# A change to a kernel

A Trainium2 kernel in Tile. Each change is traced through the code before it is run; then its result is given, and at the end why.

## The kernel

This version passes the check below. Parts that the changes do not touch are left out, as marked.

~~~python
from contextlib import ExitStack
import numpy as np
import concourse.bass as bass
import concourse.tile as tile
from concourse import mybir
F32 = mybir.dt.float32
AF = mybir.ActivationFunctionType
ALU = mybir.AluOpType
AX = mybir.AxisListType
PSUM = bass.MemoryType.PSUM
B, N, D = 2, 1024, 128
T = B * N
SEG = 512
NSEG = T // SEG
PER_B = N // SEG
TT = SEG // 128
# ... lines 17 to 19 left out
NP = H // 2
# ... lines 21 to 28 left out
G0, GD = 16, 8
E = 8
F1 = 512
NREL = 255
NKT = N // 128
# ... lines 34 to 40 stand in the diff
C_B2 = C_LNB + DEPTH
C_B1 = C_B2 + DEPTH
C_C0 = C_B1 + DEPTH * 6
C_C1 = C_C0 + B
C_EB1 = C_C1 + B
# ... lines 46 to 49 left out
NTT = N // 128
NCONST = K_TAB + 4 * NTT * DH
class WindowStep:
    def __init__(self, layer, seg, first):
        self.layer, self.seg, self.first, self.start = layer, seg, first, seg % PER_B == 0
# ... lines 55 to 59 left out
        self.step, self.t, self.before = step, t, before
class Net:
# ... lines 62 to 75 left out
    def psum(self, es, name, singles, doubles):
        self.ps1 = None
        if singles:
            self.ps1 = es.enter_context(
                self.tc.tile_pool(name=f"{name}_ps1", bufs=singles, space=PSUM)
            )
        if doubles:
            self.ps2 = es.enter_context(
                self.tc.tile_pool(name=f"{name}_ps2", bufs=doubles, space=PSUM)
# ... lines 85 to 96 left out
    def get(self, pool, shape, tag, bufs=None):
        self.n += 1
        return pool.tile(shape, F32, tag=tag, name=f"{tag}{self.n}", bufs=bufs)
    def col(self, i, rows=128):
        return self.cols[:rows, i : i + 1]
    def transposed(self, parts):
        ps = self.bank()
        for i, part in enumerate(parts):
# ... lines 105 to 107 left out
    def turn_table_loads(self):
        home = self.ctx.enter_context(
            self.tc.tile_pool(name="rel_turned", bufs=1, space=bass.MemoryType.DRAM)
        )
        self.rel = home.tile([H, 512], F32, tag="rel", name="rel_turned")
# ... lines 113 to 119 left out
        return self.get(pool, [128, H, DH], tag, bufs=bufs).rearrange("p h d -> p (h d)")
# ... lines 121 to 124 left out
    def modulation(self, which, wm, s):
        nc = self.nc
        ps = self.bank()
        for j in range(6):
            nc.tensor.matmul(
                ps[:, j * B : (j + 1) * B], wm[:, j * D : (j + 1) * D], s, start=True, stop=True
            )
        mod = self.const.tile([128, 6, B], F32, tag=f"mod{which}", name=f"mod{which}")
        nc.vector.tensor_copy(mod.rearrange("p j b -> p (j b)"), ps[:, : 6 * B])
# ... lines 134 to 136 left out
    def clamped_gates(self, mod):
        nc = self.nc
        for j in (2, 5):
            g = mod[:, j]
            size = self.small([128, B], "gsize")
# ... lines 142 to 144 left out
            sign = self.small([128, B], "gsign")
            nc.vector.tensor_scalar(sign, g, 0.0, 2.0, ALU.is_ge, ALU.mult)
            nc.vector.scalar_tensor_tensor(g, sign, -1.0, size, ALU.add, ALU.mult)
    def recurrence_loads(self):
# ... lines 149 to 166 left out
        self.load_attention(self.steps[0])
        return wm, self.load_modulation(1)
    def silu(self):
        nc = self.nc
        c = self.cols[:, C_C0 : C_C0 + 2 * B]
        s = self.small([128, 2 * B], "silu")
# ... lines 173 to 175 left out
    def recurrence_weights(self):
# ... lines 177 to 188 left out
        for w, m in ((self.w_now, mix), (self.w_old, rest)):
            nc.gpsimd.tensor_tensor(
                w, self.w_sq[:, :4], m.unsqueeze(2).to_broadcast([128, 4, D]), ALU.mult
# ... lines 192 to 197 left out
    def centred_by_two(self, out, blocks, mv, rstd, less):
        for i in range(TT):
            src = blocks[:, i * 128 : (i + 1) * 128]
            if i % 2 == 0:
                self.nc.vector.tensor_scalar(
                    out[:, i], src, mv[:, i, 0:1], rstd[:, i : i + 1], ALU.subtract, ALU.mult
                )
            else:
                self.nc.scalar.activation(
                    out[:, i], src, AF.Identity, bias=less[:, i : i + 1], scale=rstd[:, i : i + 1]
# ... lines 208 to 216 left out
    def rec_h(self, s, xn):
        b, i = s // PER_B, s % PER_B
        ps = self.transposed([xn[:, k] for k in range(TT)])
# ... lines 220 to 226 left out
    def rec_mixed(self, ps, j, s):
        b, i = s // PER_B, s % PER_B
# ... lines 229 to 232 left out
        else:
            mm(ps[:, 1:], old, h[:, : SEG - 1], start=False, stop=False)
            mm(ps[:, 0:1], old, h[:, N - 1 :], start=False, stop=True)
    def banks(self, n):
        if self.ps1 is not None:
            return [self.bank() for _ in range(n)]
        ps = self.two()
        return [ps[:, i] for i in range(n)]
    def rec_keys(self, s):
        ps = self.banks(2)
# ... lines 243 to 246 left out
        (ps,) = self.banks(1)
# ... lines 248 to 251 left out
        self.nc.scalar.activation(kv, ps, AF.Identity, bias=self.col(C_BK))
    def rec_values(self, s, ps=None):
# ... lines 254 to 257 left out
    def rec_scanned(self, s):
        nc = self.nc
        b, i = s // PER_B, s % PER_B
        ps = kv = self.rec_ps.pop(s)
# ... lines 262 to 265 left out
        if i < PER_B - 1:
# ... lines 267 to 270 left out
        (ps,) = self.banks(1)
# ... lines 272 to 276 left out
        (ps,) = self.banks(1)
        self.rec_mixed(ps, 0, s)
        g = self.gate[s] = self.get(self.work, [128, SEG], tag, bufs=bufs)
        self.nc.scalar.activation(g, ps, AF.Sigmoid, bias=self.col(C_BG))
    def mean_matrices(self):
        nc = self.nc
        heads = self.ident.rearrange("p (g c) -> p g c", c=GD)
        own = self.small([128, G0], "own_head")
        nc.vector.tensor_reduce(own, heads, AX.X, ALU.add)
        nc.vector.tensor_scalar(
            self.head_mean.rearrange("p (g c) -> p g c", c=GD),
            own.unsqueeze(2).to_broadcast([128, G0, GD]),
# ... lines 289 to 292 left out
        nc.vector.tensor_tensor(self.less_head, self.ident, self.head_mean, ALU.subtract)
# ... lines 294 to 298 left out
        (ps,) = self.banks(1)
        nc.tensor.matmul(ps, self.less_head, self.rw[s], start=True, stop=True)
# ... lines 301 to 304 left out
        (ps,) = self.banks(1)
        nc.tensor.matmul(ps, mean, self.kv[s], start=True, stop=True)
        nc.scalar.activation(ps, ps, AF.Ln, bias=self.eps)
        nc.scalar.activation(ps, ps, AF.Exp, scale=-0.5)
# ... lines 309 to 313 left out
    def rec_residual(self, s):
        nc = self.nc
        b = s // PER_B
        (ps,) = self.banks(1)
# ... lines 318 to 321 left out
        nc.scalar.activation(x, ps, AF.Identity, bias=self.out_bias[:, b : b + 1])
    def rec_out(self, s):
        nc = self.nc
        b = s // PER_B
        (ps,) = self.banks(1)
# ... lines 327 to 329 left out
    def first_centred(self, s):
        nc = self.nc
        b = s // PER_B
        (ps,) = self.banks(1)
        nc.tensor.matmul(ps, self.less_all, self.x1[s], start=True, stop=True)
        nc.scalar.activation(self.kv[s], ps, AF.Square)
        nc.scalar.mul(self.rw[s], ps, self.mod0[:, 4, b : b + 1])
    def first_deviation(self, s):
        self.deviation_of(s, self.all_mean.to_broadcast([128, 128]))
    def first_scaled(self, s, st=None):
        nc = self.nc
        b = s // PER_B
# ... lines 342 to 352 left out
    def opening(self, es, tiles):
        nc = self.nc
        first, own, other, late = 0, 1, PER_B, PER_B + 1
        zero, one, two = tiles[:3]
# ... lines 357 to 366 left out
        self.h = [px[:, b * N : (b + 1) * N] for b in range(B)]
        self.rec_moments(first)
        self.rec_moments(own)
        self.rec_deviations(first)
        normed = self.rec_centred(first)
        self.mod0 = self.modulation(0, wm0, silu[:, :B])
        self.rec_deviations(own)
        self.rec_h(first, normed)
        normed = self.rec_centred(own)
        self.rec_h(own, normed)
        self.rec_moments(other)
        self.rec_deviations(other)
        normed_other = self.rec_centred(other)
        self.rec_moments(late)
        self.mean_matrices()
        self.rec_keys(first)
        self.rec_deviations(late)
        normed_late = self.rec_centred(late)
# ... lines 385 to 388 left out
        self.prepare_pads(self.steps[0])
# ... lines 390 to 413 left out
        self.steps[0].weights = self.loaded[0]
# ... lines 415 to 489 left out
    def plan_windows(self, es, depth=DEPTH):
        self.wp = es.enter_context(self.tc.tile_pool(name="win_w", bufs=1, side="left"))
        self.right = ExitStack()
        self.wp_right = self.right.enter_context(
            self.tc.tile_pool(name="win_w_right", bufs=1, side="right")
        )
        self.order = [b * PER_B + i for i in range(PER_B) for b in range(B)]
        self.rot = [None, None]
        self.steps = [
            WindowStep(layer, s, k == 0) for layer in range(depth) for k, s in enumerate(self.order)
        ]
# ... lines 501 to 507 left out
    def first_block(self):
        tc = self.tc
        with ExitStack() as es:
            self.work = es.enter_context(tc.tile_pool(name="win", bufs=2, side="left"))
            self.work_right = self.right.enter_context(
                tc.tile_pool(name="win_right", bufs=2, side="right")
            )
            self.x1, self.x2, self.inputs = {}, {}, {}
            tiles, at = [], {}
# ... lines 517 to 522 left out
            engines = {
# ... lines 524 to 535 left out
    def window_end(self, tiles):
        second, last = tiles[-2:]
# ... lines 538 to 541 left out
        for st in self.steps[-4:-2]:
# ... lines 543 to 596 left out
    def window_pipeline(self, tiles):
# ... lines 598 to 600 left out
        for n in range(len(tiles)):
            now, next_, after, third = (tile_at(n + i) for i in range(4))
            last, second, before = (tile_at(n - i) for i in range(1, 4))
# ... lines 604 to 701 left out
        ps = self.two()
# ... lines 703 to 718 left out
        st.weights, wv, self.wo = self.loaded
        ps = self.two()
# ... lines 721 to 760 left out
        st.y = self.inputs[st.layer, st.seg]
# ... lines 762 to 764 left out
        nc, work = self.nc, self.work_right
        before = None if st.start else self.step_of[st.layer, st.seg - 1]
# ... lines 767 to 774 left out
    def rotary(self, st, a):
        nc = self.nc
        if st.seg < PER_B:
            rot = self.rot[a] = self.get(self.work_right, [128, 2, TT, DH], f"rot{a}")
            t0 = (st.seg % PER_B) * TT
            half = DH // 2
            sc = self.scales[:, a, st.layer]
            for kind in range(2):
# ... lines 783 to 785 left out
                for lo, width, other in ((0, DH, 0),) if kind == 0 else ((0, half, half), (half, half, 0)):
                    nc.gpsimd.tensor_tensor(
                        rot[:, kind, :, lo : lo + width],
                        tab[:, :, lo : lo + width],
                        sc[:, other : other + width].unsqueeze(1).to_broadcast([128, TT, width]),
                        ALU.mult,
                    )
        st.rot[a] = self.rot[a]
    def projected(self, x, a, ps=None):
        self.n += 1
        if a == 0:
            x.qk, x.sq = [None, None], [None, None]
# ... lines 798 to 813 left out
    def rotated(self, x, a, ps):
# ... lines 815 to 818 left out
        dst = x.qk[a] = self.get(self.work_right, [128, H, DH], f"qk{a}", bufs=3)
        nc.vector.tensor_tensor(
            dst,
            ps.rearrange("p a (h d) -> p (a h) d", d=DH),
            cos.unsqueeze(1).to_broadcast([128, H, DH]),
# ... lines 824 to 826 left out
        nc.vector.tensor_tensor(
            x.turned,
            halves[:, :, ::-1],
            sin.rearrange("p (e d) -> p e d", e=2).unsqueeze(1).to_broadcast([128, H, 2, half]),
            ALU.mult,
        )
    def summed(self, x, a):
        self.nc.vector.tensor_reduce(x.ss[:, a], x.sq[a], AX.X, ALU.add)
    def added(self, x, a):
        self.nc.gpsimd.tensor_tensor(
            x.qk[a], x.qk[a], x.turned.rearrange("p h e d -> p h (e d)"), ALU.add
# ... lines 838 to 843 left out
    def scaled(self, x, a, engine):
        engine.tensor_tensor(
            x.qk[a], x.qk[a], x.inv[:, a].unsqueeze(2).to_broadcast([128, H, DH]), ALU.mult
# ... lines 847 to 854 left out
    def heads(self, x):
        nc = self.nc
        x.qT = self.get(self.work_right, [128, NP, 128], "qT", bufs=1)
        for a, dst in ((0, x.qT), (1, x.kT[:, :, WIN:])):
            ps = self.two()
            flat = x.qk[a].rearrange("p h d -> p (h d)")
# ... lines 861 to 872 left out
        ps = x.scores = self.two()
# ... lines 874 to 885 left out
    def biased(self, x):
        nc = self.nc
        m = K_MASK + (KEYS if x.step.start and x.t == 0 else 0)
        mask = self.fixed[:, m : m + KEYS].unsqueeze(1).to_broadcast([128, H, KEYS])
# ... lines 890 to 895 left out
    def less_maximum(self, x):
        self.nc.gpsimd.tensor_tensor(
            x.p, x.p, x.max.unsqueeze(2).to_broadcast([128, H, KEYS]), ALU.subtract
# ... lines 899 to 901 left out
    def normalized(self, x):
# ... lines 903 to 906 left out
        nc.gpsimd.tensor_tensor(
            x.p, x.p, den.unsqueeze(2).to_broadcast([128, H, KEYS]), ALU.mult
# ... lines 909 to 911 left out
        ps = self.two()
# ... lines 913 to 924 left out
    def mixed_tokens(self, x):
        nc = self.nc
        x.px = self.get(self.work, [128, 4, H, BLK], "px", bufs=1)
        pairs = x.mixed = [self.two() for _ in range(2)]
        for old in range(2):
            for blk in range(4):
                r = slice(blk * BLK, (blk + 1) * BLK)
                nc.tensor.matmul(
                    pairs[blk // 2][:, blk % 2].rearrange("p (h q) -> p h q", q=BLK),
# ... lines 934 to 972 left out
        ps = self.two()
# ... lines 974 to 977 left out
        st.xn = self.get(self.work, [128, TT, 128], "wn_xn", bufs=1)
# ... lines 979 to 981 left out
        st.rstd = self.rstd(st.moments)
        st.less = self.small([128, TT], "wn_less")
# ... lines 984 to 997 left out
        st.w1, st.w2 = self.glu_weights
        st.hn = self.get(self.work, [128, SEG], "xf", bufs=2)
        self.scaled_features(st.xn, st.hn, self.col(C_LNG + st.layer), self.col(C_LNB + st.layer))
        st.u = []
    def glu_hidden(self, st, j):
# ... lines 1003 to 1005 left out
        ps = self.two()
# ... lines 1007 to 1014 left out
        st.u.append(u)
    def glu_outputs(self, st):
        nc = self.nc
        ps = self.two()
        for j, (f0, fn) in enumerate(FF_CHUNKS):
# ... lines 1020 to 1025 left out
    def second_block_opened(self):
        nc, io, tc = self.nc, self.io, self.tc
        def pool(name, bufs):
            return self.right.enter_context(tc.tile_pool(name=name, bufs=bufs, side="right"))
        self.right = self.ctx.enter_context(ExitStack())
        self.mw, self.moe = pool("moe_w", 1), pool("moe", 2)
        self.pieces, self.routed, self.ew = [], {}, {}
        self.right = self.ctx.enter_context(ExitStack())
        self.aw, self.att = pool("att_w", 1), pool("att", 2)
# ... lines 1035 to 1038 left out
        self.ah = [self.get(self.att, [128, N], "ah") for _ in range(B)]
        self.aqk, self.av = {}, {}
        self.load_routing()
    def first_norms(self, i):
        self.norm_pieces(self.x2[i], self.ah[0][:, i * SEG : (i + 1) * SEG], 1, 0, 0)
# ... lines 1044 to 1047 left out
    def second_block(self):
        tc = self.tc
        ET = mybir.EngineType
        engines = {ET.PE, ET.DVE, ET.Activation}
        with ExitStack() as es:
            self.disp = es.enter_context(tc.tile_pool(name="dispatch", bufs=1, side="left"))
            self.homes = es.enter_context(
                tc.tile_pool(name="dispatch_dram", bufs=1, space=bass.MemoryType.DRAM)
            )
            self.dispatch_tables()
            self.choice, self.plan, self.share, self.gathered, self.early = {}, {}, {}, {}, {}
            self.heads_out = es.enter_context(tc.tile_pool(name="att_out", bufs=1, side="left"))
            with ExitStack() as at:
# ... lines 1061 to 1067 stand in the diff
            self.rows = es.enter_context(tc.tile_pool(name="moe_rows", bufs=2, side="left"))
            rest = es.enter_context(tc.tile_pool(name="moe_rest", bufs=2, side="left"))
            self.psh = es.enter_context(tc.tile_pool(name="moe_psh", bufs=3, space=PSUM))
            self.onehot = lambda: self.get(rest, [128, N], "onehot", bufs=2)
            with tc.manual_schedule(engines=engines | {ET.SP}):
                self.experts(rest)
    def next_piece(self):
        if self.pieces:
            self.pieces.pop(0)()
    def attention(self, work):
        nc = self.nc
        tiles = [(b, c, t) for b in range(B) for c in range(NP) for t in range(NKT)]
        probs, turned = {}, {}
        qk, v = self.aqk, self.av
        oT = {}
        for n in range(len(tiles) + 3):
# ... lines 1084 to 1086 left out
            if n < len(tiles):
                b, c, t = tiles[n]
                scores = self.attention_scores(qk[b, c], t)
                if t >= NKT - 2:
                    self.attention_biased(qk[b, c], scores, t)
                negs = self.attention_maxima(scores)
            if before:
                second = self.attention_transposes(work, before[1], nc.vector.tensor_copy)
                turned[n - 2] = first, second
            if n < len(tiles):
                probs[n] = self.attention_probs(work, scores, negs)
            if last:
                lb, lc, lt = tiles[n - 3]
                if lc == 0 and lt == 0:
                    oT[lb] = self.get(self.heads_out, [128, NP, N], "aoT", bufs=1)
                self.attention_outputs(v[lb, lc], oT[lb], lc, lt, last)
            self.next_piece()
            if n >= len(tiles):
                self.next_piece()
            if last and lc == NP - 1 and lt % TT == TT - 1:
# ... lines 1107 to 1112 stand in the diff
                    qk[coming] = self.attention_qk(*coming)
                else:
                    v[coming] = self.attention_v(*coming)
            if n < len(tiles) and (b, c, t) == (0, NP - 3, 0):
                for i in range(PER_B):
                    self.norm_pieces(self.x2[PER_B + i], self.ah[1][:, i * SEG : (i + 1) * SEG], 1, 0, 1)
    def attention_qk(self, b, c):
        nc, h = self.nc, self.ah[b]
        out = []
        for a, tag in ((0, "aq"), (1, "ak")):
            ps = self.two_banks()
            for i in range(PER_B):
# ... lines 1125 to 1131 left out
            t = self.get(self.att, [128, N], tag)
# ... lines 1133 to 1137 left out
            out.append(t)
        return *out, [self.relative_bias(2 * c + par) for par in range(2)]
    def attention_v(self, b, c):
        nc, h = self.nc, self.ah[b]
        ps = self.two_banks()
# ... lines 1143 to 1150 left out
        v = self.get(self.att, [128, NKT, 128], "av")
        nc.scalar.copy(v.rearrange("p (a t) d -> p a (t d)", a=2), ps)
        return v
    def relative_bias(self, head):
        nc = self.nc
        t = self.get(self.att, [128, 3 * 128], "abias", bufs=4)
# ... lines 1157 to 1165 stand in the diff
        tok = slice(t * 128, (t + 1) * 128)
        scores = [self.two_banks() for _ in range(2)]
        for j in range(2):
            for par in range(2):
# ... lines 1170 to 1174 left out
    def attention_biased(self, qk, scores, t):
        f0, width = (128, 256) if t == NKT - 1 else (128, 128)
        for ps, bias in zip(scores, qk[2]):
            first = ps[:, 0, 0:width]
            self.nc.vector.tensor_tensor(first, first, bias[:, f0 : f0 + width][:, ::-1], ALU.add)
    def attention_maxima(self, scores):
        negs = []
        for ps in scores:
            neg = self.small([128, 1], "a_neg")
            self.nc.vector.tensor_reduce(neg, ps, AX.XY, ALU.max, negate=True)
            negs.append(neg)
        return negs
    def attention_probs(self, work, scores, negs):
        nc = self.nc
        probs = []
        for ps, neg in zip(scores, negs):
            p = self.get(work, [128, N], "ap", bufs=6)
# ... lines 1192 to 1197 left out
            probs.append(p)
# ... lines 1199 to 1201 left out
        ps = self.two_banks()
# ... lines 1203 to 1218 left out
    def attention_projected(self, seg, oT):
        nc = self.nc
        b, i = seg // PER_B, seg % PER_B
        ps = self.bank()
# ... lines 1223 to 1226 left out
        self.x3 = self.get(self.stream, [128, SEG], "x", bufs=NSEG + 1)
        nc.vector.scalar_tensor_tensor(self.x3, ps, self.mod1[:, 2, b : b + 1], self.x2[seg], ALU.mult, ALU.add)
    def norm_pieces(self, src, out, scale, bias, b, keep=None, home=None):
        nc, mod, st = self.nc, self.mod1, {}
        def tokens():
            ps = self.transposed([src[:, i * 128 : (i + 1) * 128] for i in range(TT)])
            xn = st["xn"] = keep if keep is not None else self.get(self.moe, [128, TT, 128], "ln_xn", bufs=2)
            nc.scalar.copy(xn.rearrange("p i d -> p (i d)"), ps)
        def moments():
            mv = st["mv"] = self.small([128, TT, 2], "ln_mv")
            for i in range(TT):
                one = self.small([128, 6], "ln_st")
                nc.vector.bn_stats(one, st["xn"][:, i])
                nc.vector.bn_aggr(mv[:, i], one)
        def centred():
            rstd = self.small([128, TT], "ln_rstd")
            nc.scalar.activation(rstd, st["mv"][:, :, 1], AF.Ln, bias=self.eps)
            nc.scalar.activation(rstd, rstd, AF.Exp, scale=-0.5)
            less = self.small([128, TT], "ln_less")
            nc.gpsimd.tensor_tensor(less, st["mv"][:, :, 0], rstd, ALU.mult)
            nc.gpsimd.tensor_scalar(less, less, -1.0, 1.0, ALU.mult, ALU.mult)
            xc = st["xc"] = self.get(self.moe, [128, TT, 128], "ln_xc", bufs=2)
            for i in range(TT):
                nc.scalar.activation(
                    xc[:, i],
                    st["xn"][:, i],
                    AF.Identity,
                    bias=less[:, i : i + 1],
# ... lines 1255 to 1261 stand in the diff
                out, ps, AF.Identity, bias=mod[:, bias, b : b + 1], scale=mod[:, scale, b : b + 1]
            )
        self.pieces += [tokens, moments, centred, scaled]
    def load_routing(self):
# ... lines 1266 to 1270 left out
    def spread_gates(self):
        nc = self.nc
        self.gates = self.get(self.mw, [128, B, D], "gates")
        for b in range(B):
            ps = self.bank()
            nc.tensor.matmul(
                ps[:, :D],
                self.mod1[:, 5, b : b + 1].to_broadcast([128, 128]),
# ... lines 1279 to 1283 left out
    def dispatch_tables(self):
        nc, io = self.nc, self.io
        self.count = self.get(self.disp, [128, 128], "count")
# ... lines 1287 to 1289 left out
        self.firsts = self.get(self.disp, [128, ROWS + 1], "firsts")
        nc.gpsimd.iota(
            self.firsts, [[128, ROWS + 1]], base=0, channel_multiplier=0, allow_small_or_imprecise_dtypes=True
        )
        self.pair = self.get(self.disp, [128, 2 * NKT], "pair")
        nc.gpsimd.iota(
            self.pair, [[128, 2 * NKT]], base=1, channel_multiplier=1, allow_small_or_imprecise_dtypes=True
        )
        self.spare = self.get(self.disp, [128, ROWS], "spare")
        nc.gpsimd.iota(
            self.spare,
            [[128, ROWS]],
            base=2 * N + 1,
# ... lines 1303 to 1305 left out
        self.ones = self.get(self.disp, [128, 128], "ones")
        nc.gpsimd.memset(self.ones, 1.0)
        self.earlier = self.get(self.disp, [128, 128], "earlier")
        nc.vector.tensor_scalar(self.earlier, self.count, self.pair[:, 0:1], 0.0, ALU.subtract, ALU.is_ge)
        def home(name, shape):
            return self.homes.tile(shape, F32, tag=name, name=name)
        self.table = home("expert_rows", [E, 128, EW])
# ... lines 1313 to 1315 left out
                out=self.table[e, :, F1 : 2 * F1].rearrange("p (c d) -> p c d", d=D),
                in_=io["ew2"][e].rearrange("(c p) d -> p c d", p=128),
            )
        nc.sync.dma_start(
# ... lines 1320 to 1351 stand in the diff
        def moments():
            nc.vector.tensor_copy(tokens.rearrange("p i d -> p (i d)"), st["ps"])
            mv = st["mv"] = self.small([128, TT, 2], "ln_mv")
            for i in range(TT):
                one = self.small([128, 6], "ln_st")
                nc.vector.bn_stats(one, tokens[:, i])
                nc.vector.bn_aggr(mv[:, i], one)
        def deviations():
            rstd = st["rstd"] = self.small([128, TT], "ln_rstd")
            nc.scalar.activation(rstd, st["mv"][:, :, 1], AF.Ln, bias=self.eps)
            nc.scalar.activation(rstd, rstd, AF.Exp, scale=-0.5)
        def centred():
            rstd, less = st["rstd"], self.small([128, TT], "ln_less")
            nc.vector.scalar_tensor_tensor(less, st["mv"][:, :, 0], -1.0, rstd, ALU.mult, ALU.mult)
            xc = st["xc"] = self.get(self.moe, [128, TT, 128], "ln_xc", bufs=2)
            for i in range(TT):
# ... lines 1368 to 1374 stand in the diff
        return dict(turned=turned, moments=moments, deviations=deviations, centred=centred, scaled=scaled)
    def dispatch(self, b):
        nc, st = self.nc, {}
        sel, cw = self.choice[b]
        pool = self.disp
        def get(shape, name, dtype=F32):
            self.n += 1
            return pool.tile(shape, dtype, tag=name, name=f"{name}{self.n}", bufs=1)
        def summed():
# ... lines 1384 to 1387 left out
        def counted():
            ps = st["ps"] = self.bank()
            flat = [x.rearrange("p t e -> p (t e)") for x in (sel, st["upto"])]
            nc.tensor.matmul(ps[:, : NKT * E], self.earlier, flat[0], start=True, stop=False)
# ... lines 1392 to 1396 left out
        def placed():
            ps = st["ps"]
            over = get([128, E, NKT], "over")
            nc.vector.tensor_tensor(
                over,
                ps[:, NKT * E : NKT * E + E].unsqueeze(2).to_broadcast([128, E, NKT]),
                self.firsts[:, :NKT].unsqueeze(1).to_broadcast([128, E, NKT]),
# ... lines 1404 to 1409 left out
            nc.vector.tensor_tensor(below, tri, used.unsqueeze(1).to_broadcast([128, E, E]), ALU.mult)
            first = get([128, E], "first")
            nc.vector.tensor_reduce(first, below, AX.X, ALU.add)
            own = st["own"] = get([128, NKT, E], "own")
            nc.vector.scalar_tensor_tensor(
                own,
                first.unsqueeze(1).to_broadcast([128, NKT, E]),
# ... lines 1417 to 1419 left out
                ALU.add,
            )
            nc.vector.tensor_tensor(own, own, sel, ALU.mult)
            slot = st["slot"] = get([128, 2, NKT], "slot")
# ... lines 1424 to 1429 stand in the diff
            nc.vector.tensor_tensor(
                done,
                end.unsqueeze(1).to_broadcast([128, ROWS, E]),
                self.count[:, :ROWS].unsqueeze(2).to_broadcast([128, ROWS, E]),
                ALU.is_le,
            )
            ended = get([128, ROWS], "ended")
            nc.vector.tensor_reduce(ended, done, AX.X, ALU.add)
# ... lines 1438 to 1443 stand in the diff
            nc.vector.tensor_tensor(
                past,
                slot.unsqueeze(2).to_broadcast([128, 2 * NKT, ROWS + 1]),
                self.firsts.unsqueeze(1).to_broadcast([128, 2 * NKT, ROWS + 1]),
                ALU.is_ge,
            )
            row = get([128, 2 * NKT], "row")
            nc.vector.tensor_reduce(row, past[:, :, 1:], AX.X, ALU.add)
            place = st["place"] = get([128, 2 * NKT], "place")
            nc.vector.scalar_tensor_tensor(place, row, -128.0, slot, ALU.mult, ALU.add)
            ids = st["ids"] = get([128, 2 * NKT, ROWS], "ids")
            nc.vector.tensor_tensor(ids, past[:, :, :ROWS], past[:, :, 1:], ALU.subtract)
            pair = self.pair.unsqueeze(2).to_broadcast([128, 2 * NKT, ROWS])
            nc.vector.tensor_tensor(ids, ids, pair, ALU.mult)
        def hot(c):
            h = self.onehot().rearrange("p (t f) -> p t f", f=128)
            nc.vector.tensor_tensor(
                h,
                st["place"][:, c * NKT : (c + 1) * NKT].unsqueeze(2).to_broadcast([128, NKT, 128]),
                self.count.unsqueeze(1).to_broadcast([128, NKT, 128]),
# ... lines 1464 to 1466 left out
        def listed():
            ps = st["list"] = self.bank()
            for i in range(2 * NKT):
                nc.tensor.matmul(
                    ps[:, :ROWS],
                    st["hot", i // NKT][:, i % NKT],
                    st["ids"][:, i],
                    start=i == 0,
                    stop=i == 2 * NKT - 1,
# ... lines 1476 to 1492 stand in the diff
            nc.vector.tensor_tensor(
                own, own, slot[:, 1].unsqueeze(2).to_broadcast([128, NKT, E]), ALU.is_equal
            )
            nc.vector.tensor_tensor(own, own, cw, ALU.mult)
            nc.vector.tensor_reduce(share[:, 1], own, AX.X, ALU.add)
            nc.vector.tensor_tensor(own, cw, own, ALU.subtract)
            nc.vector.tensor_reduce(share[:, 0], own, AX.X, ALU.add)
            self.share[b] = share
        return dict(
# ... lines 1502 to 1507 stand in the diff
            listed=listed,
            numbered=numbered,
            shared=shared,
        )
    def routing(self, h, sel, cw):
        nc, work = self.nc, self.moe
# ... lines 1514 to 1525 left out
        def chosen():
            other = lg.unsqueeze(2).to_broadcast([128, TT, E, E])
            own = lg.unsqueeze(3).to_broadcast([128, TT, E, E])
            above = self.get(work, [128, TT, E, E], "above", bufs=1)
            nc.vector.tensor_tensor(above, other, own, ALU.is_gt)
            same = self.get(work, [128, TT, E, E], "same", bufs=1)
            nc.vector.tensor_tensor(same, other, own, ALU.is_equal)
            tri = self.fixed[:, K_TRI : K_TRI + E * E].unsqueeze(1).to_broadcast([128, TT, E * E])
# ... lines 1534 to 1538 left out
        def exponentials():
            mx = self.small([128, TT], "r_max")
            nc.vector.tensor_reduce(mx, lg, AX.X, ALU.max)
            nc.vector.tensor_tensor(cw, lg, mx.unsqueeze(2).to_broadcast([128, TT, E]), ALU.subtract)
            nc.scalar.activation(cw, cw, AF.Exp)
        def weights():
# ... lines 1545 to 1548 left out
            nc.vector.tensor_tensor(cw, cw, den.unsqueeze(2).to_broadcast([128, TT, E]), ALU.mult)
# ... lines 1550 to 1552 left out
        st = {}
# ... lines 1554 to 1564 left out
    def experts(self, work):
        order = [(b, j) for b in range(B) for j in range(ROWS)]
        feats, hidden, weights = {}, {}, dict(self.early)
        gathered, loads = self.gathered, len(self.early)
        norm, route = self.late
        slots = self.dispatch(1)
        steps = self.late_steps(work, norm, route, slots)
# ... lines 1572 to 1578 stand in the diff
                feats[n] = self.row_features(work, order[n][0], gathered.pop(order[n]))
            if 0 <= n - 2 < len(order):
                hidden[n - 2] = self.row_hidden(work, feats.pop(n - 2), weights[n - 2])
            if 0 <= n - 4 < len(order):
# ... lines 1583 to 1591 stand in the diff
    def late_steps(self, work, norm, route, slots):
        steps = {}
        def at(n, *what):
            steps.setdefault(n, []).extend(what)
        at(0, norm["turned"])
        at(1, norm["moments"])
        at(2, norm["deviations"])
        at(4, norm["centred"])
        at(5, norm["scaled"])
# ... lines 1601 to 1611 stand in the diff
        at(26, route["weights"], slots["shared"])
        for i in range(PER_B):
            acc = self.routed[PER_B + i][1] = self.get(work, [128, TT, D], "acc1", bufs=PER_B)
            turned, biases = self.bias_pieces(self.choice[1][1][:, i * TT : (i + 1) * TT], acc)
            at(27 + 3 * i, turned)
            at(28 + 3 * i, biases)
            at(29 + 3 * i, lambda i=i: self.token_base(work, PER_B + i))
        pairs = {}
        def load(t):
            pairs[t] = self.pairs_loaded(work, 0, t)
        for t in range(NKT):
            at(36 + t // 2, lambda t=t: load(t))
# ... lines 1624 to 1640 stand in the diff
            engines={mybir.EngineType.SP},
            min_val=0,
            max_val=E - 1,
            skip_runtime_bounds_check_because="the expert is clamped",
        )
        w = self.get(work, [128, EW], "row_w", bufs=bufs)
        nc.sync.dma_start(out=w, in_=self.table[bass.ds(e, 1)].rearrange("o p c -> (o p) c"))
        return w
    def row_features(self, work, b, x):
        nc = self.nc
        ps = self.bank()
# ... lines 1652 to 1660 left out
        ps = self.psh.tile([128, 512], F32, tag="hid", name=f"hid{self.n}")
# ... lines 1662 to 1674 left out
    def row_outputs(self, work, b, j, hid, w):
        nc = self.nc
        ps = self.bank()
        for c in range(F1 // 128):
            nc.tensor.matmul(
                ps[:, :D],
                hid[:, c],
                w[:, F1 + c * D : F1 + (c + 1) * D],
# ... lines 1683 to 1696 stand in the diff
        gate = self.gates[:, seg // PER_B].unsqueeze(1).to_broadcast([128, TT, D])
        nc.vector.tensor_tensor(acc, acc, gate, ALU.mult)
        nc.vector.tensor_tensor(acc, acc, tokens, ALU.add)
# ... lines 1700 to 1713 stand in the diff
        seg, i = b * PER_B + t // TT, t % TT
        acc = self.routed[seg][1]
        for c in range(2):
            nc.vector.scalar_tensor_tensor(
# ... lines 1718 to 1729 left out
def _shape_consts():
    f = np.float32
    c = np.zeros((128, NCONST), f)
# ... lines 1733 to 1743 left out
    t = np.arange(N, dtype=f)
# ... lines 1745 to 1747 left out
    power = ((t - f(N // 2)) / f(WIN // 2)).astype(f)
# ... lines 1749 to 1757 left out
def _layout(v):
# ... lines 1759 to 1763 left out
    b1 = np.zeros((DEPTH, 2, 3 * 128), z)
# ... lines 1765 to 1798 left out
def kernel(**inputs):
# ... lines 1800 to 1813 left out
    return r.results[0]["out_0"].reshape(B, N, D)
~~~

## The check

Each version is built for the chip and then run in the instruction-level simulator with its race detector on. The run must end, and the outputs must be finite and agree with the reference within bounds. A version can fail by a data race, a semaphore race, a deadlock, NaN or inf, wrong values, a read of memory that it has not written, or a refusal by the build. The simulator fills memory that was never written with NaN and refuses most reads of bytes that still belong to an earlier tile. Tile gives a tile its slot at its first write; tiles of one tag take their slots in the order in which the code first writes them, while other ready work may be reordered; a deadlock over slots is found when the kernel is built.

## Change 1, to the kernel above

~~~diff
--- before.py
+++ after.py
@@ -34,7 +34,6 @@
 NEG = -3e38
 ROWS = 2 * NKT + E - 1
 EW = 2 * F1 + F1 // 128
-GATHER = 13
 C_MG, C_MR, C_MK, C_MV, C_BG, C_BR, C_BK, C_BV, C_BO, C_W, C_U = range(11)
 C_LNG = 11
 C_LNB = C_LNG + DEPTH
@@ -1061,7 +1060,7 @@
                 self.psum(at, "two", 0, 4)
                 work = at.enter_context(tc.tile_pool(name="att_left", bufs=2, side="left"))
                 self.onehot = lambda: self.get(work, [128, N], "ap", bufs=6)
-                with tc.manual_schedule(engines=engines):
+                with tc.manual_schedule(engines=engines | {ET.Pool}):
                     self.attention(work)
             self.right.close()
             self.psum(es, "moe", 5, 0)
@@ -1107,6 +1106,10 @@
                 seg = lb * PER_B + lt // TT
                 self.attention_projected(seg, oT[lb])
                 self.expert_tokens(seg)
+            if n == 1:
+                self.biases_less(qk[0, 0])
+            if n < len(tiles) and t == 6 and n + NKT - t < len(tiles):
+                self.biases_less(qk[tiles[n + NKT - t][:2]])
             if n < len(tiles) and t in (3, 5) and n + NKT - t < len(tiles):
                 coming = tiles[n + NKT - t][:2]
                 if t == 3:
@@ -1157,9 +1160,12 @@
         nc.sync.dma_start(
             out=t, in_=bass.AP(self.rel.tensor, head * 512 + 1, [[1, 128], [1, 3 * 128]])
         )
-        r = self.get(self.att, [128, 3 * 128], "abiasr", bufs=4)
-        nc.gpsimd.tensor_tensor(r, t, t[:, 0:1].to_broadcast([128, 384]), ALU.subtract)
-        return r
+        return t
+    def biases_less(self, qk):
+        for i, t in enumerate(qk[2]):
+            r = self.get(self.att, [128, 3 * 128], "abiasr", bufs=4)
+            self.nc.gpsimd.tensor_tensor(r, t, t[:, 0:1].to_broadcast([128, 384]), ALU.subtract)
+            qk[2][i] = r
     def attention_scores(self, qk, t):
         nc = self.nc
         q, k, _ = qk
@@ -1255,7 +1261,7 @@
                     scale=rstd[:, i : i + 1],
                 )
             if home is not None:
-                nc.sync.dma_start(out=home, in_=xc)
+                self.centred[home] = xc
         def scaled():
             ps = self.transposed([st["xc"][:, i] for i in range(TT)])
             nc.scalar.activation(
@@ -1320,32 +1326,40 @@
             out=self.table[:, :, 2 * F1 :].rearrange("e p c -> p e c"),
             in_=self.cols[:, C_EB1 : C_EB1 + E * 4].rearrange("p (e c) -> p e c", e=E),
         )
-        self.centred_rows = [home(f"centred{b}", [N, D]) for b in range(B)]
-        self.puts = [[], []]
+        self.slot_rows = [home(f"slot_rows{b}", [ROWS * 128, D]) for b in range(B)]
+        zeros = self.disp.tile([128, ROWS, D], F32, tag="slots0_0", name="zeros", bufs=1)
+        nc.gpsimd.memset(zeros, 0.0)
+        for rows in self.slot_rows:
+            nc.sync.dma_start(
+                out=rows.rearrange("(j p) d -> p j d", p=128),
+                in_=zeros,
+            )
+        self.puts, self.sends, self.centred = [[], []], [[], []], {}
         self.pair_rows = [home(f"outputs{b}", [2 * N + ROWS * 128, D]) for b in range(B)]
     def expert_tokens(self, seg):
         b, i = seg // PER_B, seg % PER_B
         tokens = self.get(self.moe, [128, TT, D], "x_tok", bufs=NSEG)
         h = self.get(self.moe, [128, SEG], "mh", bufs=1)
-        rows = self.centred_rows[b][i * SEG : (i + 1) * SEG].rearrange("(i p) d -> p i d", p=128)
         if i == 0:
             self.choice[b] = [self.get(self.disp, [128, NKT, E], f"{n}{b}") for n in ("sel", "cw")]
         sel, cw = (c[:, i * TT : (i + 1) * TT] for c in self.choice[b])
         route = self.routing(h, sel, cw)
         self.routed[seg] = [tokens, None]
         if seg == NSEG - 1:
-            self.late = self.late_norm(self.x3, h, b, tokens, rows), route
+            self.late = self.late_norm(self.x3, h, b, tokens), route
             return
-        self.norm_pieces(self.x3, h, 4, 3, b, keep=tokens, home=rows)
+        self.norm_pieces(self.x3, h, 4, 3, b, keep=tokens, home=(b, i))
         self.pieces += [route[k] for k in ("logits", "exponentials", "chosen", "weights")]
         if b == 0:
             acc = self.routed[seg][1] = self.get(self.moe, [128, TT, D], "macc", bufs=PER_B)
             self.pieces += self.bias_pieces(cw, acc)
         if b == 0 and i == PER_B - 1:
             steps = self.dispatch(b)
-            order = "summed counted placed split hot0 hot1 listed numbered shared".split()
-            self.pieces += [steps[k] for k in order] + [self.first_rows]
-    def late_norm(self, src, out, b, tokens, rows):
+            self.pieces += [steps[k] for k in ("summed", "counted", "placed")]
+            self.pieces += [lambda i=i: steps["sent"](i) for i in range(2 * NKT)]
+            self.pieces += [steps[k] for k in "split hot0 hot1 listed numbered shared".split()]
+            self.pieces.append(self.first_rows)
+    def late_norm(self, src, out, b, tokens):
         nc, mod, st = self.nc, self.mod1, {}
         def turned():
             st["ps"] = self.transposed([src[:, i * 128 : (i + 1) * 128] for i in range(TT)])
@@ -1368,7 +1382,7 @@
                 nc.vector.tensor_scalar(
                     xc[:, i], tokens[:, i], rstd[:, i : i + 1], less[:, i : i + 1], ALU.mult, ALU.add
                 )
-            nc.sync.dma_start(out=rows, in_=xc)
+            self.centred[b, PER_B - 1] = xc
         def scaled():
             ps = self.transposed([st["xc"][:, i] for i in range(TT)])
             nc.vector.tensor_scalar(out, ps, mod[:, 4, b : b + 1], mod[:, 3, b : b + 1], ALU.mult, ALU.add)
@@ -1424,6 +1438,8 @@
             nc.vector.tensor_reduce(slot[:, 1], own, AX.X, ALU.max)
             nc.vector.tensor_reduce(slot[:, 0], own, AX.X, ALU.add)
             nc.vector.tensor_tensor(slot[:, 0], slot[:, 0], slot[:, 1], ALU.subtract)
+            index = st["index"] = get([128, 2, NKT], f"index{b}", mybir.dt.uint32)
+            nc.vector.tensor_copy(index, slot)
             end = get([128, E], "end")
             nc.vector.tensor_tensor(end, first, used, ALU.add)
             done = get([128, ROWS, E], "done")
@@ -1438,6 +1454,15 @@
             expert = get([128, ROWS], f"expert{b}", mybir.dt.int32)
             nc.vector.tensor_scalar(expert, ended, E - 1.0, None, ALU.min)
             st["expert"] = expert
+        def sent(i):
+            c, t = i % 2, i // 2
+            put = nc.gpsimd.indirect_dma_start(
+                self.slot_rows[b],
+                bass.IndirectOffsetOnAxis(st["index"][:, c, t : t + 1], axis=0),
+                self.centred[b, t // TT][:, t % TT],
+                None,
+            )
+            self.put(self.sends[b], put)
         def split():
             slot = st["slot"].rearrange("p c t -> p (c t)")
             past = get([128, 2 * NKT, ROWS + 1], "past")
@@ -1476,17 +1501,11 @@
                 )
         def numbered():
             ps = st["list"][:, :ROWS]
-            pair = get([128, ROWS], "pairs")
-            nc.vector.tensor_scalar(pair, ps, -1.0, 0.0, ALU.add, ALU.max)
-            second = get([128, ROWS], "second")
-            nc.vector.tensor_scalar(second, pair, float(N), float(N), ALU.is_ge, ALU.mult)
-            tokens = get([128, ROWS], f"tokens{b}", mybir.dt.uint32)
-            nc.vector.tensor_tensor(tokens, pair, second, ALU.subtract)
             spare = get([128, ROWS], "spares")
             nc.vector.scalar_tensor_tensor(spare, ps, 0.5, self.spare, ALU.is_lt, ALU.mult)
             homes = get([128, ROWS], f"homes{b}", mybir.dt.uint32)
             nc.vector.scalar_tensor_tensor(homes, ps, -1.0, spare, ALU.add, ALU.add)
-            self.plan[b] = st["expert"], tokens, homes
+            self.plan[b] = st["expert"], homes
         def shared():
             own, slot = st["own"], st["slot"]
             share = get([128, 2, NKT], f"share{b}")
@@ -1502,6 +1521,7 @@
             summed=summed,
             counted=counted,
             placed=placed,
+            sent=sent,
             split=split,
             hot0=lambda: hot(0),
             hot1=lambda: hot(1),
@@ -1572,7 +1592,7 @@
         while self.pieces:
             self.next_piece()
         for n in range(len(order) + 4):
-            while loads < min(len(order), n + 8) and order[loads][0] in self.plan:
+            while loads < min(len(order), n + 6) and order[loads][0] in self.plan:
                 weights[loads] = self.row_weights(self.rows, *order[loads])
                 loads += 1
             if n < len(order):
@@ -1583,9 +1603,6 @@
                 self.row_outputs(work, *order[n - 4], hidden.pop(n - 4), weights.pop(n - 4))
             for step in steps.get(n, ()):
                 step()
-            j = n - GATHER
-            if 0 <= j < ROWS:
-                gathered[1, j] = self.slots_gathered(self.rows, 1, j, 20)
         loaded = [self.pairs_loaded(work, 1, t) for t in range(NKT)]
         for t in range(NKT):
             self.token_sums(work, 1, t, loaded[t])
@@ -1601,11 +1618,13 @@
         at(6, route["logits"])
         at(7, route["chosen"], slots["summed"])
         at(8, slots["counted"])
-        at(9, slots["placed"], slots["split"])
-        at(10, slots["hot0"])
-        at(11, slots["hot1"])
-        at(12, slots["listed"])
-        at(13, slots["numbered"])
+        at(9, slots["placed"], *(lambda i=i: slots["sent"](i) for i in range(2 * NKT)))
+        at(11, slots["split"])
+        at(12, slots["hot0"])
+        at(13, slots["hot1"])
+        at(14, slots["listed"])
+        at(15, slots["numbered"])
+        at(21, lambda: self.rows_loaded(work, 1, 0, 6), lambda: self.rows_loaded(work, 1, 6, ROWS))
         for i in range(PER_B):
             at(16 + i, lambda i=i: self.token_base(work, i))
         at(24, route["exponentials"])
@@ -1624,17 +1643,29 @@
             at(40 + t // 2, lambda t=t: self.token_sums(work, 0, t, pairs[t]))
         return steps
     def first_rows(self):
-        for j in range(ROWS):
-            self.gathered[0, j] = self.slots_gathered(self.disp, 0, j)
+        self.rows_loaded(self.disp, 0, 0, ROWS)
         for j in range(2):
             self.early[j] = self.row_weights(self.disp, 0, j, 2)
-    def slots_gathered(self, work, b, j, bufs=ROWS):
-        x = self.get(work, [128, D], "slots", bufs=bufs)
-        self.nc.gpsimd.indirect_dma_start(
-            x, None, self.centred_rows[b], bass.IndirectOffsetOnAxis(self.plan[b][1][:, j : j + 1], axis=0)
-        )
-        return x
-    def row_weights(self, work, b, j, bufs=8):
+    def rows_loaded(self, pool, b, j0, j1):
+        self.n += 1
+        x = pool.tile([128, j1 - j0, D], F32, tag=f"slots{b}_{j0}", name=f"slots{self.n}", bufs=1)
+        rows = self.slot_rows[b][j0 * 128 : j1 * 128].rearrange("(j p) d -> p j d", p=128)
+        self.after(self.nc.sync.dma_start(out=x, in_=rows), self.sends[b])
+        for j in range(j0, j1):
+            self.gathered[b, j] = x[:, j - j0]
+    def put(self, earlier, put):
+        for other in earlier:
+            self.tc.declare_no_dep(put.ins, other.ins, reason="their places differ")
+        earlier.append(put)
+    def after(self, load, puts):
+        for put in puts:
+            self.tc.add_manual_dep(
+                load.ins,
+                put.ins.name,
+                mybir.DependencyInfo(mybir.DependencyClass.Sync, mybir.DependencyReason.DATA),
+                reason="reads what all put",
+            )
+    def row_weights(self, work, b, j, bufs=10):
         nc = self.nc
         e = nc.values_load(
             self.plan[b][0][0:1, j : j + 1],
@@ -1683,14 +1714,12 @@
                 start=(c == 0),
                 stop=(c == F1 // 128 - 1),
             )
-        y = self.get(work, [128, D], "row_y", bufs=12)
+        y = self.get(work, [128, D], "row_y", bufs=24)
         nc.vector.tensor_tensor(y, ps[:, :D], self.gates[:, b], ALU.mult)
         put = nc.gpsimd.indirect_dma_start(
-            self.pair_rows[b], bass.IndirectOffsetOnAxis(self.plan[b][2][:, j : j + 1], axis=0), y, None
-        )
-        for other in self.puts[b]:
-            self.tc.declare_no_dep(put.ins, other.ins, reason="slots have homes of their own")
-        self.puts[b].append(put)
+            self.pair_rows[b], bass.IndirectOffsetOnAxis(self.plan[b][1][:, j : j + 1], axis=0), y, None
+        )
+        self.put(self.puts[b], put)
     def token_base(self, work, seg):
         nc = self.nc
         tokens, acc = self.routed[seg]
@@ -1700,14 +1729,7 @@
     def pairs_loaded(self, work, b, t):
         y = self.get(work, [128, 2, D], "pair_y", bufs=NKT)
         rows = self.pair_rows[b][: 2 * N].rearrange("(c t p) d -> t p c d", c=2, p=128)
-        load = self.nc.sync.dma_start(out=y, in_=rows[t])
-        for put in self.puts[b]:
-            self.tc.add_manual_dep(
-                load.ins,
-                put.ins.name,
-                mybir.DependencyInfo(mybir.DependencyClass.Sync, mybir.DependencyReason.DATA),
-                reason="reads what all rows put",
-            )
+        self.after(self.nc.sync.dma_start(out=y, in_=rows[t]), self.puts[b])
         return y
     def token_sums(self, work, b, t, y):
         nc = self.nc
~~~

### Trace

1. Hunks in order.
   - GATHER is dropped.
   - The attention phase's `manual_schedule` gains `ET.Pool`.
   - Two calls of `biases_less` are added (n == 1 and t == 6). `relative_bias` returns the raw `abias` tile, and `biases_less` makes `abiasr` (bufs 4).
   - `norm_pieces` and `late_norm` keep `xc` (tag `ln_xc`, bufs 2) in `self.centred` in place of a DMA.
   - DRAM `slot_rows` [23*128, 128] is added per batch, zeroed from tile `zeros` (tag `slots0_0`).
   - The piece order gains 16 `sent` pieces.
   - `index{b}` (uint32) and `sent(i)` are added. `numbered` loses `tokens`, so `plan` becomes a pair.
   - The weight window goes from n+8 to n+6 and `row_w` bufs from 8 to 10. Late steps are renumbered.
   - `rows_loaded`, `put` and `after` are added. `row_y` bufs go from 12 to 24.

2. Bias subtraction. Are all pairs subtracted before `attention_biased`? NKT = 8, so biased reads occur at t = 6 and 7. Group (0,0) is subtracted at n = 1. For any next group, `attention_qk` runs at t = 3 for tiles[n+5], and the subtraction at t = 6 takes tiles[n+2], the same group. Its first biased read is eight tiles later. The guard `n + NKT - t < len(tiles)` skips only the last group, which has no successor. `qk[2]` is a list inside the returned tuple, so `qk[2][i] = r` is legal. Closed.

3. Slots of those tags. At t = 6 of group g, two `abiasr` tiles for g+1 are written while the two of g are still read at t = 7. That makes four live with bufs 4, and g-1 was last read at its own t = 7. `abias` holds two tiles from t = 3 to t = 6. Closed.

4. Pool in manual order: can it stall in a cycle? Pool would wait for `abias` DMAs from SP, which is not manual here and was issued three tiles earlier, and for DVE and ACT results written earlier in program order. Each slot needed is released by an instruction that comes earlier in the code. No printed line makes Pool wait on something later.

5. `ln_xc` has two slots. Does a third norm take one before `sent` reads it? For b = 0, segments 0 and 1 fill both. `self.pieces` is FIFO: the pieces of segments 0 and 1, then summed, counted, placed, 16 sent, split and the rest. Segment 2's pieces are appended at tile (1, NP-1, 3), so its `centred` comes after all 16 sends in program order. The norms for `ah[1]` are queued at (0, NP-3, 0), ahead of segment 0's. For b = 1, segment 2 and `late_norm` take one slot each and nothing follows. `sent` is an accessor of `xc`, so its release waits for it. Closed.

6. Keys. `home=(b, i)` gives (0,0), (0,1), (1,0); `late_norm` writes `self.centred[b, PER_B - 1]`, which is (1,1). `sent` reads `self.centred[b, t // TT]` with t 0..7 and TT = 4, so 0 or 1. Trips: i = 0 gives c 0, t 0; i = 7 gives c 1, t 3; i = 15 gives c 1, t 7. All present.

7. Is the index zero-based? `earlier` is count - (p+1) >= 0, a strict order, and `row` counts k >= 1 with slot >= 128k, so `place = slot - 128*row` is in 0..127. Slot s therefore means row s//128, position s%128. `slot_rows` is viewed as `(j p) d -> p j d`, giving x[p, j]. This is the same position that `hot` and `listed` give to `homes`. At most 23 rows are used, so s < 2944. Empty slots read zeros, and their outputs go to spare homes. The cast to uint32 is of whole numbers. Consistent.

8. Order of the zeroing DMA, the sends and the load. `put` removes edges only between sends of one batch; each goes to its own slot. The edge from the zeroing write to the first send is kept. Might a later send lose it, if the history keeps only the last writer? For b = 0 Pool is in manual order, so send 2 issues after send 1 has waited for the zeroing. For b = 1 Pool is not manual. However, `rows_loaded(self.disp, 0, ...)` reuses the slot of `zeros`, so it waits for both zeroing DMAs. By step 9 Pool has row outputs computed from that load queued ahead in the code. How the builder resolves this exactly is not shown; no printed line leaves it open. The load waits on every send through `after`, with Sync dependencies. The Trainium skill's DMA page says that DMAs are ordered only by the completion semaphore, which is what this uses.

9. Duplicate destinations. The same page warns against repeated indices within one scatter. One send has one c and one t, so its 128 tokens hold 128 distinct slots. Closed.

10. Experts loop, weights. At n the loads reach n+5 and the outputs free n-4, so n-4..n+5 are live: 10 tiles, bufs 10. The load of n+5 needs the slot of n-5, freed in trip n-1. Row 23 is loaded at n = 18, and `numbered` fills `plan[1]` at step 15. Closed.

11. Late steps. placed and the sends are at 9, split 11, hot0 12, hot1 13, listed 14, numbered 15. The two hot tiles fit `onehot` bufs 2. `rows_loaded` at 21 fills gathered[1, 0..22]; the first pop of (1,0) is at n = 23. SP reaches the load after weight loads up to row 26, whose slot was freed by row 16 at n = 20, so SP is not blocked. Closed.

12. `first_rows`: `self.early` is copied at the top of `experts`. If the extra pieces ran past attention, `loads` would be 0 and rows 0 and 1 would be loaded again, which is harmless, since `gathered` is the same dict. The [128, H, DH] tile taken from two banks gives H*DH = 1024, so b = 1 has many tiles and the pieces should finish early.

13. Space in `rows` and `rest`: `slots` loses 20*512 = 10240, `row_w` gains 2*4128 = 8256 (4112 padded to 32 bytes), the `slots1_*` tiles add 23*512 = 11776, and `row_y` gains 6144. That is +15936 bytes per partition. In `disp` the 11776 bytes stay the same. The total cannot be formed, since many tiles stand in lines left out. This is a real but unsized risk.

14. Legality. The indirect DMA issues from Pool, with SBUF source [128, 128] and a [128, 1] index, as the `pair_rows` scatter does. No operand is in PSUM. The plain loads keep partitions in dim 0 on the SBUF side. The zeroing DMA has 128*23 = 2944 runs over 16 engines, far below 65,535.

15. Weighing. No fault was found. The riskiest new access is the load of `slot_rows` after 16 mutually unordered scatters onto zeroed rows, closed by `self.after(self.nc.sync.dma_start(out=x, in_=rows), self.sends[b])`. What remains is the unsized growth of step 13 and the b = 1 zeroing order of step 8. A pass is expected.

Verdict before the run: it passes the check (chance of passing: 77 in 100).

### Result

The version passed the check. It also gave the right result on a Trainium2 chip.

## Why change 1 passed

A near version deadlocked:

~~~text
DeadlockException: Deadlock detected!
Tile row_w5398_28220 (needed by I-28221, InstDMACopy from kernel.py::1678) is waiting for a slot of tag 'row_w' of pool 'moe_rows' (bufs=10); all of that tag's slots are held by row_w5319_27892, row_w5326_27921, row_w5337_27959, row_w5345_27990, row_w5368_28090, row_w5369_28095, row_w5370_28100, row_w5377_28131, row_w5384_28162, row_w5391_28191.
If the tiles on a line above must be live at the same time, raise bufs= for their tag or give some of them another tag.
  line 1833, in kernel: with tile.TileContext(nc) as tc:
~~~

From that version to this one:

~~~diff
--- before.py
+++ after.py
@@ -1593,5 +1593,5 @@
             self.next_piece()
         for n in range(len(order) + 4):
-            while loads < min(len(order), n + 10) and order[loads][0] in self.plan:
+            while loads < min(len(order), n + 6) and order[loads][0] in self.plan:
                 weights[loads] = self.row_weights(self.rows, *order[loads])
                 loads += 1
~~~

The place most likely to break is SP's manual order in `experts`, now that batch 1's slots come in through SP: `at(21, lambda: self.rows_loaded(work, 1, 0, 6), ...)`. With `n + 6`, trip n loads up to row n+5, and rows n-4 to n+5 fill the ten slots. SP reaches that load after row 26, which takes the slot row 16 freed at n = 20.

With `n + 10`, loads stop at row 22 until `numbered` fills the plan at step 15. Trip 16 then loads rows 23, 24 and 25, which fits the consecutive `row_w5368`, `row_w5369`, `row_w5370`. The ten holders are likely rows 19 to 28, and `row_w5398` row 29, loaded at n = 20. It needs row 19's slot, released by `row_outputs` in trip 23. PE is also in manual order, and in that trip it first meets `row_features` of row 23, whose input is the step-21 load, queued on SP behind row 29. That closes the cycle.

The message gives the tag, `bufs=10` and the holders; the row numbers and the PE link come from the code. The deciding rule, also from the code and message, is that a manually ordered engine cannot pass a load that waits for a slot. The near version produced no program. This version passed in the simulator and on the chip.

The trace in hindsight. The forecast was right. Step 11 decided it, with step 10's count: "SP reaches the load after weight loads up to row 26, whose slot was freed by row 16 at n = 20". Recounted, 21 + 5 = 26, 26 - 10 = 16, and row 16's outputs come at 16 + 4 = 20. The near version breaks exactly this margin.

Step 12's early finish of the pieces was a guess from a shape. Step 8's order of the batch 1 sends behind the zeroing rested partly on unseen builder behaviour. Step 13 could not form a total. The pass settles that the memory fits and that the simulator found no race in the zeroing, and the chip run gave right values.

To carry over. When a load-ahead window or its `bufs` changes on a manually ordered queue, find every other load behind it on that queue. Check that the release each blocked load waits for does not come, in another manual engine's order, after work that needs the later load.
